# A change to a kernel

A Trainium2 kernel in raw Bass. Each change is traced through the code before it is run; then its result is given, and at the end why.

## The inputs

From the reference program:

~~~python
kernel_name = 'mk_decoder_preln_d4_seqx_r8_aa96a4'
~~~

The reference program's inputs, by name, type and shape:

~~~text
x: float32 [32, 64, 128]
ctx_1024: float32 [32, 64, 128]
L0_attn_Wq: float32 [128, 128]
L0_attn_bq: float32 [128]
L0_attn_Wk: float32 [128, 128]
L0_attn_bk: float32 [128]
L0_attn_Wv: float32 [128, 128]
L0_attn_bv: float32 [128]
L0_attn_rel_bias: float32 [31, 16]
L0_attn_Wo: float32 [128, 128]
L0_attn_bo: float32 [128]
L0_xattn_wqg: float32 [128]
L0_xattn_bqg: float32 [128]
L0_xattn_wkg: float32 [128]
L0_xattn_bkg: float32 [128]
L0_xattn_wvg: float32 [128]
L0_xattn_bvg: float32 [128]
L0_xattn_wql: float32 [128]
L0_xattn_bql: float32 [128]
L0_xattn_wkl: float32 [128]
L0_xattn_bkl: float32 [128]
L0_xattn_wvl: float32 [128]
L0_xattn_bvl: float32 [128]
L0_xattn_wp: float32 [128]
L0_xattn_bp: float32 [128]
L0_ffn_Wr: float32 [128, 8]
L0_ffn_W1: float32 [8, 128, 512]
L0_ffn_b1: float32 [8, 512]
L0_ffn_W2: float32 [8, 512, 128]
L0_ffn_b2: float32 [8, 128]
L1_attn_W_qkv: float32 [128, 3072]
L1_attn_W_o1: float32 [1024, 128]
L1_attn_W_o2: float32 [128, 128]
L1_attn_gamma: float32 [128]
L1_xattn_W_q: float32 [128, 128]
L1_xattn_W_k: float32 [128, 128]
L1_xattn_W_v: float32 [128, 128]
L1_xattn_W_o: float32 [128, 128]
L1_ffn_gate_weight: float32 [8, 128]
L1_ffn_ln_gamma: float32 [128]
L1_ffn_ln_beta: float32 [128]
L1_ffn_wi: float32 [8, 128, 512]
L1_ffn_wo: float32 [8, 512, 128]
L1_ffn_conf_w1: float32 [64, 128]
L1_ffn_conf_b1: float32 [64]
L1_ffn_conf_w2: float32 [1, 64]
L1_ffn_conf_b2: float32 [1]
L1_ffn_comp_w: float32 [1, 128]
L1_ffn_comp_b: float32 [1]
L2_attn_W_DQ: float32 [64, 8]
L2_attn_W_UQ: float32 [8, 64]
L2_attn_W_DKV: float32 [128, 8]
L2_attn_W_UKV: float32 [16, 128]
L2_attn_W_QR: float32 [64, 8]
L2_attn_W_KR: float32 [64, 8]
L2_attn_W_O: float32 [8, 8]
L2_attn_q_norm_w: float32 [8]
L2_attn_k_norm_w: float32 [8]
L2_xattn_igate_kernel: float32 [384, 4]
L2_xattn_igate_bias: float32 [4]
L2_xattn_fgate_kernel: float32 [384, 4]
L2_xattn_fgate_bias: float32 [4]
L2_xattn_outnorm_scale: float32 [128]
L2_ffn_rms_weight: float32 [128]
L2_ffn_gate_w: float32 [8, 128]
L2_ffn_w1: float32 [8, 448, 128]
L2_ffn_w2: float32 [8, 128, 448]
L2_ffn_w3: float32 [8, 448, 128]
L3_attn_Wq: float32 [128, 128]
L3_attn_Wk: float32 [128, 128]
L3_attn_Wv: float32 [128, 128]
L3_attn_Wo: float32 [128, 128]
L3_attn_bo: float32 [128]
L3_attn_rel_emb: float32 [17]
L3_xattn_Wq: float32 [128, 128]
L3_xattn_bq: float32 [128]
L3_xattn_Wk: float32 [128, 128]
L3_xattn_bk: float32 [128]
L3_xattn_Wv: float32 [128, 128]
L3_xattn_bv: float32 [128]
L3_xattn_Wo: float32 [128, 128]
L3_xattn_bo: float32 [128]
L3_ffn_n1_w: float32 [128]
L3_ffn_qkv_w: float32 [384, 128]
L3_ffn_o_w: float32 [128, 128]
L3_ffn_n2_w: float32 [128]
L3_ffn_gate_w: float32 [8, 128]
L3_ffn_up_w: float32 [512, 128]
L3_ffn_down_w: float32 [128, 512]
~~~

## The kernel

This version passes the check below. Parts that the changes do not touch are left out, as marked.

~~~python
from collections import namedtuple
from contextlib import ExitStack
import numpy as np
import concourse.bass as bass
from concourse import mybir
F32 = mybir.dt.float32
ALU = mybir.AluOpType
ACT = mybir.ActivationFunctionType
AX = mybir.AxisListType
P = 128
D = 128
B, S = 32, 64
# ... lines 13 to 18 left out
LT = 8
# ... lines 20 to 164 left out
class Core:
    def __init__(self, nc, ctx, where, big):
# ... lines 167 to 170 left out
        self.small = self.buf("small", [P, max(a + n for a, n, _ in where.values())])
        self.big = {"L1_qkv": self.buf("L1_qkv", big["L1_qkv"])}
        self.ring = self.buf("expert_ring", [P, SLOTS, big["L2f"][2]])
        self.row_of = {n: big[n][2] for n in ("L0f", "L1f", "L2f")}
        self.nt, self.own_tiles = NT, slice(0, NT)
        self.x = self.buf("x", [P, NT, D])
        self.h = self.buf("h", [P, NT, D])
        self.hn = self.buf("hn", [P, NT, D])
        self.hT = self.buf("hT", [P, GROUP])
        self.ctx_tok = self.hn
        self.ctxT = self.buf("ctxT", [P, GROUP])
        self.q = self.buf("q", [P, 2 * HT * P])
        self.scaled_bias = self.buf("scaled_bias", [P, 1])
        self.oT = self.buf("oT", [P, GROUP])
        self.att = self.buf("att", [P, NT, D])
        self.norm_places = [(self.buf(f"stats_{k}", [P, NT, 6]), self.buf(f"moments_{k}", [P, NT, 2]),
                             self.buf(f"var_eps_{k}", [P, NT]), self.buf(f"rstd_{k}", [P, NT]))
                            for k in range(2)]
        self.stats, self.moments, self.var_eps, self.rstd = self.norm_places[0]
        self.row_max = self.buf("row_max", [P, NT, HEADS])
        self.row_inv = self.buf("row_inv", [P, NT, HEADS])
        self.bias0 = self.buf("bias0", [P, HEADS * S])
        self.decay3 = self.buf("decay3", [P, S])
        self.vx = self.buf("vx", [P, 2 * HT, 2, HEADS // 2, 2 * (HD + 1)])
        self.minus_half = self.buf("minus_half", [P, 2 * HEADS])
        self.q_of_h = self.buf("q_of_h", [P, 3 * D])
        self.gate_of_ctx = self.buf("gate_of_ctx", [P, 8])
        self.v_of_h = self.buf("v_of_h", [P, D])
        self.tiny = self.buf("tiny", [P, NT, 16, E])
        self.row_open = self.buf("row_open", [P, 1])
        self.count_open = self.ctx.enter_context(nc.sbuf_tensor("count_open", [1, 1], mybir.dt.int32))
        self.index = self.ctx.enter_context(nc.sbuf_tensor("index", [P, NT, E], mybir.dt.uint32))
        self.arena = self.buf("arena", [P, ROOMS * HEADS * S])
# ... lines 204 to 209 left out
    def buf(self, name, shape):
        return self.ctx.enter_context(self.nc.sbuf_tensor(name, list(shape), F32))
# ... lines 212 to 221 left out
class SomeTiles(Core):
    def __init__(self, c, first, end):
        own, columns = slice(first, end), slice(first * P, end * P)
        self.nt, self.own_tiles = end - first, own
# ... lines 226 to 236 left out
        self.row_max, self.row_inv = c.row_max[:, own], c.row_inv[:, own]
        self.tiny, self.index = c.tiny[:, own], c.index[:, own]
def bcast(ap, dim, n):
    ap = ap.unsqueeze(dim)
    shape = list(ap.shape)
    shape[dim] = n
    return ap.to_broadcast(shape)
# ... lines 244 to 280 left out
def scale(v, m, src, dst, u, n=1):
    v.wait_ge(m.rstd, u + 1)
    for t in range(u * n, u * n + n):
        v.tensor_scalar(dst[:, t], src[:, t], m.moments_of[:, t, 0:1], m.rstd_of[:, t:t + 1],
                        ALU.subtract, ALU.mult).then_inc(m.normed, 1)
# ... lines 286 to 307 left out
def norm_scale(c, v, s, src, dst, q, kind="mean", weight=None, shift=None):
    v.wait_ge(s.rstd, q + 1)
    for t in tiles_of(q):
# ... lines 311 to 313 left out
        else:
            v.tensor_scalar(dst[:, t], src[:, t], c.moments[:, t, 0:1], c.rstd[:, t:t + 1],
                            ALU.subtract, ALU.mult).then_inc(s.scaled, 1)
# ... lines 317 to 335 left out
def attention(c, n, keys_from="h", mode="plain", q_scale=1.0, exp_scale=1.0, bias=False,
              out_bias=False, rms=False, loads=None):
    nc, nt = c.nc, c.nt
    quarters = nt // HT
    c.turn_over()
    s = signals(c, "turned_ps turned q_ps k_ps v_ps q_ready keys_ready vx_ready kx_ready scores_ps factored scored "
                "max_ready shifted probs_ready probsT_ps probsT_ready o_ps inv_ready att_ready oT_ps "
# ... lines 343 to 347 left out
    latent, sparse = mode == "latent", mode == "sparse"
    if latent:
        l = signals(c, "maps_ps copied squared sums means root step q_normed k_normed k_weighted k_added")
    if sparse:
        sp = signals(c, "row_starts top less_max summed candidates tau compared row_open open_ps count_open step "
# ... lines 353 to 359 left out
    if sparse:
        places = [c.room(k) for k in (3, 4, 5, 8, 9, 10)]
        places += [c.ring[:].rearrange("p s n -> p (s n)")[:, k * 1024:(k + 1) * 1024] for k in range(2)]
        buf = lambda t: places[t]
    else:
        buf = lambda t: c.room(3 + t % 3)
# ... lines 366 to 372 left out
    values_ps = lambda t, u, b: c.ps[part(u), 6 + t % 2, 384 + b * 64:448 + b * 64] if latent else \
# ... lines 374 to 378 left out
    scores_read = s.shifted if mode == "plain" else s.factored if mode == "decay" else s.scored
    values_taken = lambda q: 2 * HT * q if latent else 2 * q
    lag = 1 if mode in ("sparse", "bias") else 2
    with nc.Block() as block:
# ... lines 383 to 388 left out
        def _(pe):
# ... lines 390 to 403 left out
            def values_of(t):
                wv = c.v_of_h[:] if latent else c.w(n + "_wv")
# ... lines 406 to 409 left out
            def values(q):
# ... lines 411 to 445 left out
            def turn_probs(t):
                pe.wait_ge(s.probs_ready, t + 1)
                for k in range(2):
                    if t >= 1:
                        pe.wait_ge(s.probsT_ready, 2 * (t - 1) + k + 1)
                    for j in range(4):
                        last = pe.transpose(c.ps[:, 2 + k, j * P:(j + 1) * P],
                                            buf(t)[:, (4 * k + j) * P:(4 * k + j + 1) * P], c.w("ident"))
                    last.then_inc(s.probsT_ps, 1)
            def weigh_values(t):
                if t >= 2:
                    pe.wait_ge(s.y_added, t - 1)
                pe.wait_ge(s.vx_ready, 2 * (t + 1) if latent else 2 * (t // HT + 1))
# ... lines 459 to 472 left out
            if latent:
# ... lines 474 to 478 left out
            if sparse:
                for t in range(nt):
                    scores(t)
                    if t == 0:
                        values(0)
                        turn(1)
                        keys_and_queries(1)
                        values(1)
# ... lines 487 to 489 left out
            for k in range(nt + lag + 2):
                ahead, step = k // HT + 1, k % HT
                if not sparse:
                    if k < nt:
                        scores(k)
                    if k == 0 and not latent:
                        values(0)
                    if ahead < quarters and step == 0:
                        turn(ahead)
                if 0 <= k - lag < nt:
                    turn_probs(k - lag)
                if 0 <= k - lag - 2 < nt:
                    turn_output(k - lag - 2)
                if 0 <= k - lag - 1 < nt:
                    weigh_values(k - lag - 1)
                if 0 <= k - lag - 2 < nt:
                    project(k - lag - 2)
                if ahead < quarters and not sparse:
                    if latent and step < 2:
                        for t in range(HT * ahead + 2 * step, HT * ahead + 2 * step + 2):
                            latent_maps(t)
                    if latent and step == 3:
                        latent_turn(ahead)
                    if not latent and step == 1:
                        keys_and_queries(ahead)
                    if not latent and step == 2:
                        values(ahead)
        @block.scalar
        def _(act):
# ... lines 519 to 521 left out
            def take_keys(q):
                act.wait_ge(s.k_ps, q + 1)
                if q >= 2:
                    act.wait_ge(s.kx_ready, HT * (q - 1))
                if bias:
                    act.activation(keys(q), c.ps[:, 7], ACT.Identity, bias=c.w(n + "_bk")).then_inc(s.keys_ready, HT)
                else:
                    act.copy(keys(q), c.ps[:, 7]).then_inc(s.keys_ready, HT)
            def take_queries(q):
                act.wait_ge(s.q_ps, q + 1)
                if q >= 2:
                    act.wait_ge(s.scores_ps, HT * (q - 1))
                if bias:
                    act.wait_ge(s.bias_scaled, 1)
                    act.activation(queries(q), c.ps[:, 6], ACT.Identity, bias=c.scaled_bias[:], scale=q_scale)\
                        .then_inc(s.q_ready, HT)
                elif latent:
                    act.activation(queries(q), c.ps[:, 6], ACT.Identity, scale=c.w("L2a_qn")).then_inc(s.q_ready, HT)
                else:
                    act.copy(queries(q), c.ps[:, 6]).then_inc(s.q_ready, HT)
            def take_values(q):
                act.wait_ge(s.v_ps, q + 1)
                if q >= 2:
                    act.wait_ge(s.o_ps, HT * (q - 1))
                ring = slice(HT * (q % 2), HT * (q % 2) + HT)
                for u in range(2):
                    act.copy(c.vx[part(u), ring].rearrange("p t b j n -> p (t b) j n")[:, :, :, u * 9:u * 9 + HD],
                             c.ps[part(u), 7].rearrange("p (g j d) -> p g j d", j=HEADS // 2, d=HD))\
                        .then_inc(s.vx_ready, 1)
            def take_maps(t):
                act.wait_ge(l.maps_ps, t + 1)
                if t >= 4:
                    act.wait_ge(l.k_added, t - 3)
                if t >= 8:
                    act.wait_ge(s.o_ps, t - 7)
                act.copy(maps(t), maps_ps(t)).then_inc(l.copied, 1)
                for u in range(2):
                    act.copy(c.vx[part(u), t % 8, :, :, u * 9:u * 9 + HD],
                             c.ps[part(u), 6 + t % 2, 384:512].rearrange("p (b j d) -> p b j d", b=2, d=HD))\
                        .then_inc(s.vx_ready, 1)
                act.wait_ge(l.copied, t + 1)
                act.activation(squares(t), maps(t)[:, 0:2 * D], ACT.Square).then_inc(l.squared, 1)
            def take_roots(q):
                act.wait_ge(l.means, q + 1)
                act.activation(of_tiles(q, 1), of_tiles(q, 0), ACT.Sqrt).then_inc(l.root, 1)
            def weights(k):
                if sparse:
                    act.wait_ge(sp.less_tau, k + 1)
                else:
                    act.wait_ge(s.shifted, k + 1)
                act.activation(buf(k), buf(k), ACT.Relu if sparse else ACT.Exp,
                               scale=exp_scale).then_inc(s.probs_ready, 1)
            take_turned(0)
            if latent:
                for t in tiles_of(0):
                    take_maps(t)
                take_roots(0)
                take_queries(0)
                take_keys(0)
            else:
                take_keys(0)
                take_queries(0)
            if sparse:
                for t in range(nt):
                    act.wait_ge(s.scores_ps, t + 1)
                    act.copy(buf(t), scores_ps).then_inc(s.scored, 1)
                    if t == 0:
                        take_values(0)
                        take_turned(1)
                        take_keys(1)
                        take_queries(1)
                        take_values(1)
            for k in range(nt + lag + 2):
                ahead, step = k // HT + 1, k % HT
                if k < nt and sparse:
                    weights(k)
                if not sparse:
                    if k == 0 and not latent:
                        take_values(0)
                    if ahead < quarters and step == 0:
                        take_turned(ahead)
                t = k - lag
                if 0 <= t < nt:
                    for j in range(2):
                        act.wait_ge(s.probsT_ps, 2 * t + j + 1)
                        if t >= 2:
                            act.wait_ge(s.o_ps, t - 1)
                        act.copy(probsT(t)[:, j * 512:(j + 1) * 512], c.ps[:, 2 + j])\
                            .then_inc(s.probsT_ready, 1)
                t = k - lag - 2
                if 0 <= t < nt:
                    act.wait_ge(s.oT_ps, t + 1)
                    if bias:
                        act.activation(c.oT[:, tok(t)], oT_ps(t), ACT.Identity, bias=c.w(n + "_bv"))\
                            .then_inc(s.oT_ready, 1)
                    else:
                        act.copy(c.oT[:, tok(t)], oT_ps(t)).then_inc(s.oT_ready, 1)
                if k < nt and not sparse:
                    weights(k)
                if ahead < quarters and not sparse:
                    if latent and step < 2:
                        for t in range(HT * ahead + 2 * step, HT * ahead + 2 * step + 2):
                            take_maps(t)
                    if latent and step == 2:
                        take_roots(ahead)
                    if latent and step == 3:
                        take_queries(ahead)
                        take_keys(ahead)
                    if not latent and step == 1:
                        take_keys(ahead)
                        take_queries(ahead)
                    if not latent and step == 2:
                        take_values(ahead)
        @block.gpsimd
        def _(g):
            c.begin(g)
            if bias:
                g.tensor_scalar(c.scaled_bias[:], c.w(n + "_bq"), q_scale, None, ALU.mult)\
                    .then_inc(s.bias_scaled, 1)
            if rms:
                for q in range(2):
                    norm_gpsimd(c, g, r, 1e-6, q, "rms")
            if sparse:
                row_starts = c.room(6)[:, 0:nt * HEADS * TOP]
                g.memset(row_starts, 1.0).then_inc(sp.row_starts, 1)
                g.wait_ge(sp.row_starts, 1)
                g.memset(row_starts.rearrange("p (r k) -> p r k", k=TOP)[:, :, 0], 0.0)\
                    .then_inc(sp.row_starts, 1)
            def spread_keys(t):
                g.wait_ge(s.keys_ready, t + 1)
                if t >= 2:
                    g.wait_ge(s.scores_ps, t - 1)
                of_tile = c.room(2)[:, in_ring(t)].rearrange("p (b k) -> p b k", b=2)
# ... lines 655 to 664 stand in the diff
                    norm_gpsimd(c, g, r, 1e-6, k // HT + 2, "rms")
        @block.vector
        def _(v):
            def latent_sums(t):
                v.wait_ge(l.squared, t + 1)
                v.tensor_reduce(sums(t), heads(squares(t)), AX.X, ALU.add).then_inc(l.sums, 1)
            def latent_means(q):
                v.wait_ge(l.sums, HT * (q + 1))
                mean = of_tiles(q, 0)
                v.tensor_scalar(mean, mean, 1.0 / HD, 1.1920929e-07, ALU.mult, ALU.add).then_inc(l.means, 1)
            def latent_norms(q):
                mean, inv, work = (of_tiles(q, k) for k in range(3))
                v.wait_ge(l.root, q + 1)
                v.reciprocal(inv, inv).then_inc(l.step, 1)
                v.wait_ge(l.step, 5 * q + 1)
                v.tensor_tensor(work, mean, inv, ALU.mult).then_inc(l.step, 1)
                v.wait_ge(l.step, 5 * q + 2)
                v.tensor_tensor(work, work, inv, ALU.mult).then_inc(l.step, 1)
                v.wait_ge(l.step, 5 * q + 3)
                v.tensor_scalar(work, work, -0.5, 1.5, ALU.mult, ALU.add).then_inc(l.step, 1)
                v.wait_ge(l.step, 5 * q + 4)
                v.tensor_tensor(inv, inv, work, ALU.mult).then_inc(l.step, 1)
                v.wait_ge(l.step, 5 * q + 5)
                for t in tiles_of(q):
                    v.tensor_tensor(heads(c.att[:, t]), heads(maps(t)[:, 0:D]),
                                    bcast(rms_of(t)[:, 0:HEADS], 2, HD), ALU.mult).then_inc(l.q_normed, 1)
                for t in tiles_of(q):
                    v.tensor_tensor(heads(c.hn[:, t]), heads(maps(t)[:, D:2 * D]),
                                    bcast(rms_of(t)[:, HEADS:2 * HEADS], 2, HD), ALU.mult)\
                        .then_inc(l.k_normed, 1)
                for t in tiles_of(q):
                    v.wait_ge(l.k_normed, t + 1)
                    v.tensor_tensor(c.hn[:, t], c.hn[:, t], c.w("L2a_kn"), ALU.mult).then_inc(l.k_weighted, 1)
                for t in tiles_of(q):
                    v.wait_ge(l.k_weighted, t + 1)
                    v.tensor_tensor(c.hn[:, t], c.hn[:, t], maps(t)[:, 2 * D:3 * D], ALU.add).then_inc(l.k_added, 1)
            def shift(t):
                shaped = buf(t).rearrange("p (h k) -> p h k", k=S)
                if t >= 3:
                    v.wait_ge(s.probsT_ps, 2 * (t - 2))
                ps = scores_ps.rearrange("p (h k) -> p h k", k=S)
                v.wait_ge(s.scores_ps, t + 1)
                if mode == "bias":
                    v.tensor_tensor(buf(t), scores_ps, c.bias0[:], ALU.add).then_inc(s.scored, 1)
                elif mode == "decay":
                    v.tensor_tensor(shaped, ps, bcast(c.decay3[:], 1, HEADS), ALU.mult).then_inc(s.factored, 1)
                    v.wait_ge(s.factored, t + 1)
                    v.tensor_tensor(shaped, shaped, bcast(c.w("causal"), 1, HEADS), ALU.add)\
                        .then_inc(s.scored, 1)
                elif mode != "plain":
                    v.tensor_tensor(shaped, ps, bcast(c.w("causal"), 1, HEADS), ALU.add).then_inc(s.scored, 1)
                values = ps
                if mode != "plain":
# ... lines 718 to 725 stand in the diff
                v.reciprocal(c.row_inv[:, t], o[:, :, HD]).then_inc(s.inv_ready, 1)
                v.wait_ge(s.inv_ready, t + 1)
                v.tensor_tensor(heads(c.att[:, t]), o[:, :, 0:HD], bcast(c.row_inv[:, t], 2, HD),
                                ALU.mult).then_inc(s.att_ready, 1)
            def add(t):
                x = c.h if rms else c.x
                v.wait_ge(s.y_ps, t + 1)
                v.tensor_tensor(x[:, t], x[:, t], y_ps(t), ALU.add).then_inc(s.y_added, 1)
                if out_bias:
                    v.wait_ge(s.y_added, t + 1)
                    v.tensor_tensor(x[:, t], x[:, t], c.w(n + "_bo"), ALU.add).then_inc(s.biased, 1)
            def less_threshold(t):
                shaped = buf(t).rearrange("p (h k) -> p h k", k=S)
                v.tensor_tensor(shaped, shaped, bcast(c.row_inv[:, t], 2, S), ALU.subtract)\
                    .then_inc(sp.less_tau, 1)
            if rms:
                for q in range(2):
                    norm_measure(c, v, r, c.h, q)
                for q in range(2):
                    norm_scale(c, v, r, c.h, c.hn, q, "rms", c.w(n + "_n1"))
            if latent:
                for t in tiles_of(0):
                    latent_sums(t)
                latent_means(0)
                latent_norms(0)
            if sparse:
                thresholds(c, v, s, sp, buf)
            for k in range(nt + lag + 3):
                ahead, step = k // HT + 1, k % HT
                if k < nt:
                    if sparse:
                        less_threshold(k)
                    else:
                        shift(k)
                if 0 <= k - lag - 1 < nt:
                    normalise(k - lag - 1)
                if 0 <= k - lag - 2 < nt:
                    add(k - lag - 2)
                    if not rms:
                        v.wait_ge(s.biased if out_bias else s.y_added, k - lag - 1)
                        measure(v, following, c.x, k - lag - 2)
                if not rms and 0 <= k - lag - 3 < nt:
                    scale(v, following, c.x, c.h, k - lag - 3)
                if latent and ahead < quarters:
                    if step in (1, 2):
                        for t in range(HT * ahead + 2 * step - 2, HT * ahead + 2 * step):
                            latent_sums(t)
                    if step == 2:
                        latent_means(ahead)
                    if step == 3:
                        latent_norms(ahead)
                if rms and ahead + 1 < quarters:
                    if step == 2:
                        norm_measure(c, v, r, c.h, ahead + 1)
                    if step == 3:
                        norm_scale(c, v, r, c.h, c.hn, ahead + 1, "rms", c.w(n + "_n1"))
def thresholds(c, v, s, sp, z):
    by_row = lambda a: a.rearrange("p (r k) -> p r k", k=TOP)
    count = c.nt * HEADS * TOP
    top, sums = by_row(c.room(7)[:, 0:count]), by_row(c.room(0)[:, 0:count])
    of_head = c.row_max[:].rearrange("p t h -> p (t h)")
    tau = c.row_inv[:].rearrange("p t h -> p (t h)")
    open_rows = c.tiny[:, 0].rearrange("p a b -> p (a b)")
    for t in range(c.nt):
        v.wait_ge(s.scored, t + 1)
        for h in range(HEADS):
            last = v.max(out=top[:, HEADS * t + h], in_=z(t)[:, h * S:(h + 1) * S])
        last.then_inc(sp.top, 1)
    v.wait_ge(sp.top, c.nt)
    v.tensor_copy(of_head, top[:, :, 0]).then_inc(s.max_ready, 1)
    v.wait_ge(s.max_ready, 1)
    v.tensor_tensor(top, top, bcast(of_head, 2, TOP), ALU.subtract).then_inc(sp.less_max, 1)
    v.wait_ge(sp.less_max, 1)
    flat = lambda a: a.rearrange("p r k -> p (r k)")
    v.wait_ge(sp.row_starts, 2)
    v.tensor_tensor_scan(flat(sums), c.room(6)[:, 0:c.nt * HEADS * TOP], flat(top), 0.0, ALU.mult, ALU.add)\
        .then_inc(sp.summed, 1)
    v.wait_ge(sp.summed, 1)
    v.scalar_tensor_tensor(out=sums, in0=sums, scalar=-1.0,
                           in1=bcast(c.w("inverse_rank")[:, 0:TOP], 1, c.nt * HEADS), op0=ALU.add,
# ... lines 806 to 816 left out
    with v.If(open_count > 0):
# ... lines 818 to 820 left out
        for t in range(c.nt):
# ... lines 822 to 824 left out
def sort_rows(c, v, step, t, z):
    spare = [c.room(6), c.room(7)]
    shaped = lambda a: a.rearrange("p (h k) -> p h k", k=S)
    done = (SORT_STEPS + 4) * t + 3
    src, at = spare[1], 0
    v.tensor_tensor(shaped(src), shaped(z), bcast(c.row_max[:, t], 2, S), ALU.subtract).then_inc(step, 1)
# ... lines 831 to 852 left out
    v.scalar_tensor_tensor(out=shaped(src), in0=shaped(sums), scalar=-1.0,
# ... lines 854 to 856 left out
    v.tensor_reduce(c.row_inv[:, t], shaped(src), AX.X, ALU.max).then_inc(step, 1)
    v.wait_ge(step, done + at + 3)
def channel_attention(c):
    nc = c.nc
    c.turn_over()
    s = signals(c, "q_scaled q_ready k0_scaled k1_scaled k0_ready k1_ready v_ready scores_ps max_ready shifted "
# ... lines 863 to 881 left out
    with nc.Block() as block:
# ... lines 883 to 913 left out
        def _(act):
# ... lines 915 to 917 left out
            act.wait_ge(s.shifted, 1)
# ... lines 919 to 928 left out
        def _(v):
# ... lines 930 to 936 left out
            v.tensor_reduce(stat(0), score_ps, AX.X, ALU.max).then_inc(s.max_ready, 1)
            v.wait_ge(s.max_ready, 1)
            v.tensor_tensor(score, score_ps, bcast(stat(0), 3, 32), ALU.subtract).then_inc(s.shifted, 1)
# ... lines 940 to 977 left out
def experts(c, n, top, gated):
# ... lines 979 to 1002 left out
    with nc.Block() as block:
# ... lines 1004 to 1135 left out
        def _(v):
# ... lines 1137 to 1162 left out
            if n == "L1f":
                v.tensor_tensor(T[:, :, 5], T[:, :, 0], spread(T[:, :, 1, 0:1]), ALU.subtract).then_inc(s.gap, 1)
# ... lines 1165 to 1186 left out
            else:
                v.tensor_tensor(T[:, :, 5, 0:1], T[:, :, 1, 1:2], T[:, :, 1, 0:1], ALU.subtract)\
# ... lines 1189 to 1237 left out
def rotary_attention(c):
# ... lines 1239 to 1241 left out
    s = signals(c, TURN + "plain_ps by_cos by_sin q_rotated k_rotated v_ps v_ready scores_ps "
                "scored max_ready shifted exp_ready sum_ready inv_ready probs_ready probsT_ps "
# ... lines 1244 to 1249 left out
    values = lambda t: c.room((3, 7)[t % 2])
# ... lines 1251 to 1253 left out
    with nc.Block() as block:
# ... lines 1255 to 1259 left out
        def _(pe):
# ... lines 1261 to 1306 left out
            def weigh_values(t):
# ... lines 1308 to 1310 left out
                for q in range(CH):
                    u, m = q % 2, q // 2
                    for a in range(2):
                        for b in range(2):
                            last = pe.matmul(c.ps[part(a), 6 + u, m * P + b * S:m * P + b * S + S],
                                             values(t)[part(u), b * 512 + m * P + a * 64:b * 512 + m * P + a * 64 + 64],
# ... lines 1317 to 1346 left out
        def _(act):
# ... lines 1348 to 1350 left out
            for k in range(NT + 1):
                t = k - 1
                if t >= 0:
                    act.wait_ge(s.shifted, t + 1)
                    act.activation(probs, probs, ACT.Exp, scale=WH ** -0.5).then_inc(s.exp_ready, 1)
                if k < NT:
# ... lines 1357 to 1359 left out
                    act.copy(values(k), banks(4)).then_inc(s.v_ready, 1)
# ... lines 1361 to 1388 left out
        def _(v):
# ... lines 1390 to 1404 left out
            def soften(t):
# ... lines 1406 to 1411 left out
                v.tensor_reduce(c.row_max[:, t], cos(probs), AX.X, ALU.max).then_inc(s.max_ready, 1)
                v.wait_ge(s.max_ready, t + 1)
                v.tensor_tensor(cos(probs), cos(probs), bcast(c.row_max[:, t], 2, S), ALU.subtract)\
                    .then_inc(s.shifted, 1)
                v.wait_ge(s.exp_ready, t + 1)
                v.tensor_reduce(c.row_max[:, t], cos(probs), AX.X, ALU.add).then_inc(s.sum_ready, 1)
                v.wait_ge(s.sum_ready, t + 1)
                v.reciprocal(c.row_inv[:, t], c.row_max[:, t]).then_inc(s.inv_ready, 1)
# ... lines 1420 to 1442 left out
def matrix_lstm(c):
# ... lines 1444 to 1446 left out
    s = signals(c, TURN + "gates_ps gates_ready magnitude exp_ready log_ready floor log_f "
                "decay_ps decay input spread level_ps masked max_ready shifted weights_ready top floor_exp "
                "qk_ps qk_weighted sum_ready absolute least eps_added inv_ready CT_ps CT_ready o_ps normed "
                "values head_stats head_moments head_eps head_rstd centred scaled_heads gained added")
# ... lines 1451 to 1462 left out
    values = c.room(7, 2).rearrange("p (t b d) -> p t b d", t=LT, b=2)
    with nc.Block() as block:
        @block.sync
        def _(sp):
            for b in range(2):
                for u in range(2):
                    sp.dma_start(values[part(u), :, b], c.context[0, part(b), c.own_tiles]).then_inc(s.values, 16)
        @block.tensor
        def _(pe):
# ... lines 1472 to 1506 left out
            pe.wait_ge(s.values, 4 * 16)
            for t in range(LT):
                for b in range(2):
                    for h in range(H4):
                        at = (2 * t + h // 2) * P + b * S
                        last = pe.matmul(c.ps[part(b), 2 * (t // 4) + h % 2, t % 4 * P + h * W:t % 4 * P + h * W + W],
                                         CT[part(h % 2), at:at + S],
                                         values[part(h % 2), t, b, h * W:h * W + W],
# ... lines 1515 to 1517 left out
        def _(act):
# ... lines 1519 to 1524 left out
            act.wait_ge(s.shifted, 1)
# ... lines 1526 to 1545 left out
        def _(v):
# ... lines 1547 to 1556 left out
            v.tensor_tensor(T(3), T(2), T(1), ALU.subtract).then_inc(s.log_f, 1)
# ... lines 1558 to 1560 left out
            v.tensor_tensor(T(4), enter, T(13), ALU.subtract).then_inc(s.input, 1)
# ... lines 1562 to 1572 left out
            v.tensor_reduce(T(5), weights, AX.X, ALU.max).then_inc(s.max_ready, 1)
            v.wait_ge(s.max_ready, 1)
            for t in range(LT):
                last = v.tensor_tensor(weights[:, t], weights[:, t], bcast(T(5)[:, t], 2, S), ALU.subtract)
            last.then_inc(s.shifted, 1)
# ... lines 1578 to 1614 left out
            for half in range(2):
                own = slice(4 * half, 4 * half + 4)
                v.tensor_tensor(hs[:, own], hs[:, own], bcast(moments[:, own, :, 0], 3, W), ALU.subtract)\
# ... lines 1618 to 1633 left out
def gated_mlp(c):
    nc = c.nc
    c.turn_over()
    s = signals(c, NORM + "turned_ps turned logits_ps logits_ready top_ready less_max exps total inv prob "
# ... lines 1638 to 1640 left out
    with nc.Block() as block:
# ... lines 1642 to 1681 left out
        def _(act):
# ... lines 1683 to 1697 left out
            act.wait_ge(s.less_max, 1)
# ... lines 1699 to 1707 left out
        def _(v):
# ... lines 1709 to 1720 left out
            v.tensor_tensor(T[:, :, 2], T[:, :, 1], T[:, :, 1, 0:1].to_broadcast([P, NT, E]), ALU.subtract)\
                .then_inc(s.less_max, 1)
# ... lines 1723 to 1831 left out
STAGES = {
    "L0a": lambda c: attention(c, "L0a", mode="bias", q_scale=HD ** -0.5, bias=True, out_bias=True),
# ... lines 1834 to 1838 left out
    "L2a": lambda c: attention(c, "L2a", mode="latent", exp_scale=HD ** -0.5, loads="L2f"),
    "L2x": lambda c: by_parts(c, 2 * HT, matrix_lstm),
    "L2f": lambda c: experts(c, "L2f", 2, True),
    "L3a": lambda c: attention(c, "L3a", mode="decay", exp_scale=HD ** -0.5, out_bias=True),
    "L3x": lambda c: by_parts(c, 2 * HT, lambda c: attention(c, "L3x", "ctx", mode="sparse", q_scale=HD ** -0.5,
                                                             bias=True, out_bias=True)),
    "L3f": lambda c: (attention(c, "L3f", mode="causal", exp_scale=HD ** -0.5, rms=True),
# ... lines 1846 to 1874 left out
~~~

## The check

Each version is built for the chip and then run in the instruction-level simulator with its race detector on. The run must end, and the outputs must be finite and agree with the reference within bounds. A version can fail by a data race, a semaphore race, a deadlock, NaN or inf, wrong values, a read of memory that it has not written, or a refusal by the build. The simulator fills memory that was never written with NaN and refuses most reads of bytes that still belong to an earlier tile.

## Change 1, to the kernel above

~~~diff
--- before.py
+++ after.py
@@ -616,6 +616,9 @@
                             .then_inc(s.oT_ready, 1)
                     else:
                         act.copy(c.oT[:, tok(t)], oT_ps(t)).then_inc(s.oT_ready, 1)
+                if latent and step == 3 and ahead < quarters:
+                    take_queries(ahead)
+                    take_keys(ahead)
                 if k < nt and not sparse:
                     weights(k)
                 if ahead < quarters and not sparse:
@@ -624,9 +627,6 @@
                             take_maps(t)
                     if latent and step == 2:
                         take_roots(ahead)
-                    if latent and step == 3:
-                        take_queries(ahead)
-                        take_keys(ahead)
                     if not latent and step == 1:
                         take_keys(ahead)
                         take_queries(ahead)
@@ -655,10 +655,16 @@
                 g.tensor_tensor(kx(t).rearrange("p (b h k) -> p b h k", b=2, k=S), bcast(of_tile, 2, HEADS // 2),
                                 bcast(bcast(c.w("head_of_row"), 2, S), 1, 2), ALU.mult)\
                     .then_inc(s.kx_ready, 1)
+            def less_max(t):
+                shaped = buf(t).rearrange("p (h k) -> p h k", k=S)
+                g.wait_ge(s.max_ready, t + 1)
+                g.tensor_tensor(shaped, shaped, bcast(c.row_max[:, t], 2, S), ALU.subtract).then_inc(s.shifted, 1)
             behind = nt if sparse else lag + 3
             for k in range(nt + behind):
                 if k < nt:
                     spread_keys(k)
+                if 0 <= k - 1 < nt and mode not in ("plain", "sparse"):
+                    less_max(k - 1)
                 if not rms and 0 <= k - behind < nt:
                     invert(c, g, following, k - behind)
                 if rms and k % HT == 2 and k // HT + 2 < quarters:
@@ -718,8 +724,9 @@
                     values = shaped
                     v.wait_ge(s.scored, t + 1)
                 v.tensor_reduce(c.row_max[:, t], values, AX.X, ALU.max).then_inc(s.max_ready, 1)
-                v.wait_ge(s.max_ready, t + 1)
-                v.tensor_tensor(shaped, values, bcast(c.row_max[:, t], 2, S), ALU.subtract).then_inc(s.shifted, 1)
+                if mode == "plain":
+                    v.wait_ge(s.max_ready, t + 1)
+                    v.tensor_tensor(shaped, values, bcast(c.row_max[:, t], 2, S), ALU.subtract).then_inc(s.shifted, 1)
             def normalise(t):
                 o = o_ps(t).rearrange("p (h d) -> p h d", d=HD + 1)
                 v.wait_ge(s.o_ps, t + 1)
~~~

### Trace

1. The diff, hunk by hunk.
 - ACT loop: `take_queries(ahead)` and `take_keys(ahead)` for latent step 3 now come before `weights(k)`. They touch `c.ps[:, 6]`, `c.ps[:, 7]`, the query and key rings, `q_ready` and `keys_ready`.
 - ACT loop: the same two calls are removed from after `weights(k)`.
 - GpSimd: a new `less_max(t)` waits `max_ready`, reads `buf(t)` and `row_max[:, t]`, writes `buf(t)` and increments `shifted`. It is called at trip k for tile k-1, after `spread_keys(k)`, in every mode but plain and sparse.
 - VectorE `shift`: the `max_ready` wait and the subtract stay for plain only.

2. Operand legality of `less_max`. In plain mode `values = ps` is PSUM, which the Trainium skill's PSUM page says GpSimd can never touch. That mode is excluded. In the others `values = shaped`, which is `buf(t)`, an SBUF room. `row_max[:, t]` is SBUF [P, HEADS], broadcast to [P, HEADS, S]. The neighbouring `spread_keys` already runs a broadcast `tensor_tensor` on this engine, with all operands starting at partition 0. The access is legal.

3. Is every byte `less_max(t)` reads written and ordered? On VectorE, bias, latent and causal write `buf(t)` with `.then_inc(s.scored, 1)`; decay does so after `factored`. `v.wait_ge(s.scored, t + 1)` then precedes the reduce that writes `row_max[:, t]` and increments `max_ready`. So `g.wait_ge(s.max_ready, t + 1)` covers the maximum and, through the earlier wait, the scores. The removed wait on VectorE protected only the removed subtract; its counterpart is the GpSimd wait.

4. Does a later writer overtake it? `buf = lambda t: c.room(3 + t % 3)`, so `shift(t+3)` reuses the room. It waits `probsT_ps >= 2 * (t + 1)`. That count comes from `turn_probs(t)`, which waits `probs_ready >= t + 1`, from `weights(t)`, which waits `shifted >= t + 1`, from `less_max(t)`. For t = 0, `shift(3)` waits for 2. The chain orders the reuse. `row_max[:, t]` has a separate column per tile, and no printed line in these modes rewrites it within the stage.

5. Does `shifted` have two sources? Plain increments it on VectorE only, the other dense modes on GpSimd only. Sparse has neither, and its `weights` waits `less_tau`. Each tile adds one, from one queue the skill calls strict FIFO, so the ACT wait for k + 1 keeps its meaning. `less_max` and `spread_keys` do not feed each other: `spread_keys` reads room 2 and writes `kx(t)`, whose definition is left out, while `less_max` uses rooms 3 to 5.

6. PSUM release. `scores_read` is `factored` for decay and `scored` for the other changed modes. Neither moved, and both mark the VectorE read of the score bank. Only plain releases the bank by `shifted`, and there the old code remains.

7. Can the new GpSimd order deadlock? `less_max(k-1)` follows `spread_keys(k)`, so `weights(3)` needs `shifted >= 4`, hence `spread_keys(4)`, which waits `keys_ready >= 5`, hence `take_keys(1)`. Non-latent modes run `take_keys(1)` at ACT trip 1, after `weights(1)`. `weights(1)` needs only `spread_keys(2)`: keys 3 of the 4 already given, and `scores_ps >= 1`. No cycle there.

8. Latent, trip 3. With the old ACT order `weights(3)` would have stood ahead of `take_keys(1)`, closing a cycle; the moved calls remove it. Does `take_queries(1)` now wait on something behind `weights(3)`? It waits `q_ps >= 2`, from PE `latent_turn(1)` at the end of PE trip 3. Before that PE does `scores(3)`, `turn_probs(1)` (probs from ACT trip 1, `probsT_ready` 2 from ACT trip 2) and `weigh_values(0)`. VectorE must reach `latent_norms(1)`: `shift(3)` needs `probsT_ps` 2 and `scores_ps` 4; `normalise(0)` needs `o_ps` 1; `root >= 2` comes from `take_roots(1)` at ACT trip 2. That follows `weights(2)`, which needs `less_max(2)` after `spread_keys(3)`: keys 4, scores 2. Nothing printed needs `weights(3)`. The interior of `latent_turn` is left out.

9. Latent, middle trip 7. PE: `turn_probs(5)` needs probs 6; `turn_output(3)` needs the tile 3 output normalised at VectorE trip 6; `weigh_values(4)` needs `y_added` 3 from trip 6; `project(3)` needs the oT copy, which ACT issues before the moved calls. VectorE: `normalise(4)` needs `o_ps` 5; `add(3)` needs `project(3)`; `scale(2)` needs `rstd` 3 from GpSimd trip 7 (`behind` = 5). That trip holds `spread_keys(7)` (keys 8, scores 6), `less_max(6)` (maximum 7), then the invert. `latent_norms(2)` follows, then `latent_turn(2)`, then ACT `take_queries(2)` with `scores_ps >= 4` and `take_keys(2)` with `kx_ready >= 4`. Then `keys_ready` is 12, `spread_keys(8)` and `less_max(7)` run, and `weights(7)` proceeds.

10. Ends. With nt 16, trip 11 repeats this for quarter 3. At trip 15 `ahead` is 4, so nothing is taken. `less_max(15)` runs at GpSimd trip 16, within `range(nt + behind)`, and `spread_keys` has stopped. Bias has lag 1, `behind` 4: `scale(k-4)` meets the invert of GpSimd trip k, preceded by `less_max(k-1)`, which needs only VectorE trip k-1.

11. The rms case (L3f). GpSimd trip 2 runs `spread_keys(2)`, `less_max(1)`, then `norm_gpsimd` for quarter 2, measured at VectorE trip 2. VectorE `norm_scale` for quarter 2 is at trip 3, after `shift(3)` and `normalise(0)`. `normalise(0)` needs `weights(0)`, so `less_max(0)`, at GpSimd trip 1. `shift(3)` needs `scores(3)`, which PE can give only after `spread_keys(3)` on GpSimd; that one follows `norm_gpsimd`, which needs only trip 2 of VectorE. No cycle.

12. Ring overwrites by the moved ACT calls. Queries of quarter 2 reuse the ring of quarter 0 behind `scores_ps >= 4`; keys behind `kx_ready >= 4`. Both guards moved with the calls, and `weights` touches only rooms 3 to 5. Banks 6 and 7 are read behind `q_ps` and `k_ps`, as before.

13. Weighing. Arithmetic is the same fp32 subtract of the row maximum on another engine. The riskiest new access is the in-place GpSimd write of `buf(t)`, closed by `g.wait_ge(s.max_ready, t + 1)` before and `act.wait_ge(s.shifted, k + 1)` after. The riskiest ordering is latent trip 3, opened by the moved `take_keys`. Left-out PE waits remain a small uncertainty. The forecast is a pass.

Verdict before the run: it passes the check (chance of passing: 88 in 100).

### Result

The version passed the check. It also gave the right result on a Trainium2 chip.

## Why change 1 passed

A near version deadlocked:

~~~text
DeadlockException: Deadlock detected!
simulate(): machine quiescent with 13 timeline(s) still parked — deadlock:
  The program has branches, so an instruction said to be still to come may never run.
  Core 0: PL is stuck at I-12051 (EventSemaphore, just before kernel.py:655): signal_1_6 (Sem170) is 4 and must be >= 5. ACT I-11806 (TensorCopy, kernel.py:529) would add 4, but comes 4 instructions after I-11802, where ACT is stuck; 16 more instructions would add to it.
  Core 0: SP is stuck at I-12639 (EventSemaphore, just before kernel.py:1476): barrier_Pool_Activation_PE_DVE_SP_release (Sem97) is 0 and must be >= 1. PL I-12642 (EventSemaphore, just before kernel.py:209) woul
~~~

From that version to this one:

~~~diff
--- before.py
+++ after.py
@@ -617,4 +617,7 @@
                     else:
                         act.copy(c.oT[:, tok(t)], oT_ps(t)).then_inc(s.oT_ready, 1)
+                if latent and step == 3 and ahead < quarters:
+                    take_queries(ahead)
+                    take_keys(ahead)
                 if k < nt and not sparse:
                     weights(k)
@@ -625,7 +628,4 @@
                     if latent and step == 2:
                         take_roots(ahead)
-                    if latent and step == 3:
-                        take_queries(ahead)
-                        take_keys(ahead)
                     if not latent and step == 1:
                         take_keys(ahead)
~~~

The risky place is latent mode, trip 3, once the subtract sits on GpSimd. `less_max(k - 1)` follows `spread_keys(k)`, so `weights(3)`, which waits `s.shifted` at 4, needs `spread_keys(4)` first. That waits `g.wait_ge(s.keys_ready, t + 1)`, a count of 5. `take_keys(0)` gives only 4; the next 4 come from `take_keys(1)`. This version issues `take_queries(ahead)` and `take_keys(ahead)` before `weights(k)` when `latent and step == 3`, so the count reaches 8 without `weights(3)`.

The near version kept both calls after `weights(k)`. Its message has PL waiting for `signal_1_6` (4, needing 5), with the ACT copy that would add 4 standing 4 instructions after the one where ACT is stuck. Counted from the listing, line 655 is the `tensor_tensor` of `spread_keys` and line 529 the copy of `take_keys`, so the count is `keys_ready` and the copy is that of `take_keys(1)`. The printed part of the message does not name what ACT waits for, but the repair moves the calls across `weights(k)` alone, whose only wait in this mode is the one on `shifted`. SP's barrier is downstream.

The data stay ordered: GpSimd waits `max_ready`, which follows the `scored` wait, and ACT waits `shifted` before the exponential.

The deciding rule comes from the code, and the message bears it out: each engine meets its waits in program order, so an increment placed behind a wait cannot help to satisfy that wait. The version also gave the right result on the chip.

The trace in hindsight. The forecast was right. Steps 7 and 8 decided it: step 7 derives that `weights(3)` needs `spread_keys(4)` and `keys_ready >= 5`, and step 8 says the old ACT order would have closed "a cycle", which the near version's message confirms. Step 8 rested on the left-out interior of `latent_turn`, and step 12 on the unprinted key ring when it says `weights` touches "only rooms 3 to 5" and so does not meet the moved copies. The pass settles for the simulator, and the right result for that chip run, the doubt of step 13 about left-out PE waits.

To carry over. When a step moves to another engine's in-order queue, list the waits that now stand ahead of it there, and check that no increment they need is issued behind a wait on the moved step's own signal at that trip's count or a later one; run this at the trip where a batched signal such as `keys_ready` runs out.
